# Regrouping the LoRA units into quads on every second group, with one PSUM pair for their results, a lead of five, and the split, copy and wait schedule reworked to match

A Trainium2 kernel in raw Bass, reviewed for correctness before it was run.

## The reference

~~~python
import numpy as np
import jax
import jax.numpy as jnp
def _softmax(x, axis=-1):
    return jax.nn.softmax(x, axis=axis)
def _gelu(x):
    return jax.nn.gelu(x, approximate=True)
def _silu(x):
    return jax.nn.silu(x)
def _sigmoid(x):
    return jax.nn.sigmoid(x)
def _layernorm(x, axis=-1, eps=1e-05):
    m = jnp.mean(x, axis=axis, keepdims=True)
    v = jnp.var(x, axis=axis, keepdims=True)
    return (x - m) / jnp.sqrt(v + eps)
def _scatter_add(tgt, idx, src, axis=0):
    return tgt.at[idx].add(src)
def _segment_sum(src, seg, n):
    return jax.ops.segment_sum(src, seg, n)
kernel_name = 'mk_adaln_ffn_d1_seqx_r4_86e2f0'
def setup_inputs(seed: int=0):
    np.random.seed(seed)
    _w = jnp.asarray
    def _rec_inputs():
        import jax
        import jax.numpy as jnp
        _rk = jax.random.key(seed)
        x = -7.109e-05 + 0.9999 * jax.random.normal(jax.random.fold_in(_rk, 1), (8, 256, 1024), jnp.float32)
        _lenS = 256 - jax.random.randint(jax.random.fold_in(_rk, 7), (8,), 0, max(1, 256 // 4) + 1, jnp.int32)
        _lenS2 = 256 - jax.random.randint(jax.random.fold_in(_rk, 8), (8,), 0, max(1, 256 // 4) + 1, jnp.int32)
        itok_B_0_15 = jax.random.randint(jax.random.fold_in(_rk, 11), (8,), 0, 16, jnp.int32)
        return (x, itok_B_0_15)
    x, itok_B_0_15 = _rec_inputs()
    def _L0_cond_setup():
        import jax, jax.numpy as jnp
        import numpy as np
        MAX_LORAS = 16
        IN, OUT = (1024, 1024)
        B, S = (8, 512)
        key = jax.random.key(seed)
        k1, k2, k3 = jax.random.split(key, 3)
        x = jax.random.normal(k1, (B, S, IN), dtype=jnp.float32)
        adapter_ids = jax.random.randint(k2, (B,), 0, MAX_LORAS)
        weight = jax.random.normal(k3, (MAX_LORAS, OUT, IN), dtype=jnp.float32) * 0.02
        return {'x': x, 'adapter_ids': adapter_ids, 'weight': weight}
    _L0_cond_all = _L0_cond_setup()
    _L0_cond_in = {k: v for k, v in _L0_cond_all.items() if k in ('weight',)}
    del _L0_cond_all
    def _L0_ffn_setup():
        import jax, jax.numpy as jnp
        import numpy as np
        B, L, H, Dh, M = (4, 512, 16, 64, 256)
        D = H * Dh
        key = jax.random.key(seed)
        kx, ku, kd, kp = jax.random.split(key, 4)
        x = jax.random.normal(kx, (B, L, D), dtype=jnp.float32)
        up = jax.random.normal(ku, (H, Dh, M), dtype=jnp.float32)
        down = jax.random.normal(kd, (H, M, Dh), dtype=jnp.float32)
        perm = jax.random.permutation(kp, D)
        return {'x': x, 'up': up, 'down': down, 'perm': perm}
    _L0_ffn_all = _L0_ffn_setup()
    _L0_ffn_in = {k: v for k, v in _L0_ffn_all.items() if k in ('up', 'down', 'perm')}
    del _L0_ffn_all
    return {'x': x, 'itok_B_0_15': itok_B_0_15, 'L0_cond_weight': _L0_cond_in['weight'], 'L0_ffn_up': _L0_ffn_in['up'], 'L0_ffn_down': _L0_ffn_in['down'], 'L0_ffn_perm': _L0_ffn_in['perm']}
def reference(x, itok_B_0_15, L0_cond_weight, L0_ffn_up, L0_ffn_down, L0_ffn_perm):
    import jax
    import jax.numpy as jnp
    def _L0_cond_ref(x, adapter_ids, weight):
        import jax, jax.numpy as jnp
        import numpy as np
        MAX_LORAS = 16
        IN, OUT = (1024, 1024)
        B, S = (8, 512)
        w = weight[adapter_ids]
        return jnp.einsum('bsi,boi->bso', x, w)
    def _L0_ffn_ref(x, up, down, perm):
        import jax, jax.numpy as jnp
        import numpy as np
        B, L, H, Dh, M = (4, 512, 16, 64, 256)
        D = H * Dh
        b, l, Dm = x.shape
        h, d = (up.shape[0], up.shape[1])
        unperm = jnp.argsort(perm)
        t = x.reshape(b * l, Dm)
        t = t[:, perm]
        t = t.reshape(b * l, h, d)
        t = jnp.einsum('bhd,hdm->bhm', t, up)
        t = jax.nn.gelu(t, approximate=False)
        t = jnp.einsum('bhm,hmd->bhd', t, down)
        t = t.reshape(b * l, h * d)
        t = t[:, unperm]
        out = t.reshape(b, l, Dm)
        return out
    x = x + _L0_ffn_ref(_L0_cond_ref(x, itok_B_0_15, L0_cond_weight), L0_ffn_up, L0_ffn_down, L0_ffn_perm)
    return x
_drawn_inputs = setup_inputs
def setup_inputs(seed=0):
    import zlib
    import numpy as np
    out = dict(_drawn_inputs(seed))
    spreads = {}
    factors = {}
    for name, (base, spread) in spreads.items():
        noise = np.random.default_rng([zlib.crc32(name.encode()), seed]).standard_normal(out[name].shape)
        drawn = base * np.exp(spread * noise) if base else spread * noise
        out[name] = jnp.asarray(drawn.astype(out[name].dtype))
    for name, factor in factors.items():
        out[name] = (out[name] * factor).astype(out[name].dtype)
    return out
~~~

## The kernel before

This version passed the check below.

~~~python
from contextlib import ExitStack
import numpy as np
import concourse.bass as bass
from concourse import mybir
F32 = mybir.dt.float32
F32R = mybir.dt.float32r
I32 = mybir.dt.int32
ALU = mybir.AluOpType
ACT = mybir.ActivationFunctionType
P = 128
B, S, D = 8, 256, 1024
NW = 16
H, DH, M = 16, 64, 256
KT = D // P
OU = 256
OT = OU // P
LPB = D // OU
BC = 2
CH = B // BC
TOK = BC * S
LU = BC * LPB
FU = H // 2
MT = M // P
HALF = KT // 2
NL = B * LPB
NF = CH * FU
FIRST = [(0, 1), (1, 3), (3, 5), (5, KT)]
PIECES = len(FIRST)
X_BY_ACT = 2
WARM = 4
WRAW, WS, XS = 4, 2, 2
YS, TG, SS, HS, XR = 4, 6, 2, 4, 8
PAIR, LEAD = 2, 6
L_GROUPS = NL // PAIR
PAIRS = NF // PAIR
GROUPS = PAIRS + LEAD + 1
UP_GROUPS = (4, 5)
UP_HEADS = FU // len(UP_GROUPS)
UP_AFTER, DOWN_AFTER = 7, 9
def build(nc, x_cols, x_rows, w, up, down, perm, ids, out_rows):
    y_rows = nc.dram_tensor("y_rows", [CH * D, TOK], F32, kind="Internal").ap()
    ctx = ExitStack()
    with ctx:
        def sb(name, shape, dt):
            return ctx.enter_context(nc.sbuf_tensor(name, shape, dt))
        def pb(name, shape):
            return ctx.enter_context(nc.psum_tensor(name, shape, F32))
        def sem(name):
            return ctx.enter_context(nc.semaphore(name))
        idx = sb("idx", [P, CH, FU], I32)
        w_raw = sb("w_raw", [P, WRAW, KT, OU], F32)
        w_hi = sb("w_hi", [P, WS, KT, OU], F32R)
        w_lo = sb("w_lo", [P, WS, KT, OU], F32R)
        x_raw = sb("x_raw", [P, KT, S], F32)
        x_hi = sb("x_hi", [P, XS, KT, S], F32R)
        x_lo = sb("x_lo", [P, XS, KT, S], F32R)
        up_hi = sb("up_hi", [P, FU, M], F32R)
        up_lo = sb("up_lo", [P, FU, M], F32R)
        down_sb = sb("down_sb", [P, H, MT, DH], F32)
        y_out = sb("y_out", [P, YS, OT, S], F32)
        t_raw = sb("t_raw", [P, TG, TOK], F32)
        t_hi = sb("t_hi", [P, SS, TOK], F32R)
        t_lo = sb("t_lo", [P, SS, TOK], F32R)
        hidden = sb("hidden", [P, HS, MT, 2, TOK], F32)
        rows = sb("rows", [P, XR, TOK], F32)
        ones = rows[:, 0, :]
        up_raw = hidden[:, 0, :, :, :].rearrange("p m h t -> p (m h t)").rearrange("p (f m) -> p f m", f=FU)
        ps = [pb(f"ps{i}", [P, 2, TOK]) for i in range(4)]
        perm_in = sem("perm_in")
        first_w_in = [sem(f"first_w_in{n}") for n in range(PIECES)]
        first_x_in = [sem(f"first_x_in{n}") for n in range(PIECES)]
        second_w_in = [sem(f"second_w_in{n}") for n in range(2)]
        w_in = [sem(f"w_in{i}") for i in range(WRAW)]
        x_in = sem("x_in")
        up_in = sem("up_in")
        down_in = sem("down_in")
        y_parked = [sem(f"y_parked{i}") for i in range(YS)]
        t_in = [sem(f"t_in{i}") for i in range(TG)]
        rows_in = [sem(f"rows_in{i}") for i in range(XR)]
        out_written = [sem(f"out_written{i}") for i in range(XR)]
        ones_set = sem("ones_set")
        first_w_hi = sem("first_w_hi")
        first_w_lo = sem("first_w_lo")
        first_x_hi = sem("first_x_hi")
        first_x_lo = sem("first_x_lo")
        idx_ready = sem("idx_ready")
        w_hi_done = sem("w_hi_done")
        w_lo_done = sem("w_lo_done")
        x_hi_done = sem("x_hi_done")
        x_lo_done = sem("x_lo_done")
        up_hi_done = sem("up_hi_done")
        up_lo_done = sem("up_lo_done")
        lora_done = sem("lora_done")
        y_copied = sem("y_copied")
        t_hi_done = sem("t_hi_done")
        t_lo_done = sem("t_lo_done")
        up_done = sem("up_done")
        gelu_done = sem("gelu_done")
        down_done = sem("down_done")
        added = sem("added")
        block = ctx.enter_context(nc.Block(no_gpsimd_drain=True))
        def lora_of(j):
            return range(PAIR * j, PAIR * (j + 1)) if j < L_GROUPS else range(0)
        def up_of(j):
            return range(PAIR * (j - LEAD), PAIR * (j - LEAD + 1)) if 0 <= j - LEAD < PAIRS else range(0)
        def down_of(j):
            return range(PAIR * (j - LEAD - 1), PAIR * (j - LEAD)) if 0 <= j - LEAD - 1 < PAIRS else range(0)
        def up_banks(f, m):
            j = f // PAIR + LEAD
            return ps[2 * ((j + f) % 2) + m]
        def down_bank(f):
            j = f // PAIR + LEAD + 1
            return ps[2 * (j % 2)][:, f % 2, :]
        def y_bank(g, o):
            if g == 0 and o == 1:
                return ps[0][:, 0, 0:S]
            return ps[2 * ((g // PAIR + 1) % 2) + 1][:, g % 2, o * S:(o + 1) * S]
        def y_banks(g):
            return ps[2 * ((g // PAIR + 1) % 2) + 1][:, g % 2, :].rearrange("p (o s) -> p o s", o=OT)
        def split_ahead(j):
            return L_GROUPS - 1 <= j and j + 1 - LEAD < PAIRS
        def w_landed(g):
            return 16 * (g // WRAW + (g % WRAW > 1))
        @block.sync
        def _(sp):
            def adapter_of(b):
                return sp.value_load(ids[0:1, b:b + 1], min_val=0, max_val=NW - 1)
            def w_rows(adapter, i, k):
                return w[bass.ds(adapter * LPB + i, 1), :, k, :].rearrange("a p k o -> (a p) k o")
            def load_w(g, adapter):
                if g == WRAW:
                    sp.wait_ge(first_w_lo, PIECES)
                elif g > WRAW:
                    sp.wait_ge(w_lo_done, 2 * (g - WRAW))
                sp.dma_start(w_raw[:, g % WRAW, :, :], w_rows(adapter, g % LPB, slice(0, KT))).then_inc(w_in[g % WRAW], 16)
            def load_x(b):
                if b == 1:
                    sp.wait_ge(first_x_lo, PIECES)
                else:
                    sp.wait_ge(x_lo_done, b - 1)
                sp.dma_start(x_raw[:, :, :], x_cols[b, :, :, :]).then_inc(x_in, 16)
            adapter = adapter_of(0)
            for n in range(PIECES):
                k = slice(*FIRST[n])
                sp.dma_start(w_raw[:, 0, k, :], w_rows(adapter, 0, k)).then_inc(first_w_in[n], 16)
                if n + 1 >= X_BY_ACT and n + 1 < PIECES:
                    k = slice(*FIRST[n + 1])
                    sp.dma_start(x_raw[:, k, :], x_cols[0, :, k, :]).then_inc(first_x_in[n + 1], 16)
            for n in range(2):
                k = slice(n * HALF, (n + 1) * HALF)
                sp.dma_start(w_raw[:, 1, k, :], w_rows(adapter, 1, k)).then_inc(second_w_in[n], 16)
            for g in range(2, NL):
                if g % LPB == 0:
                    adapter = adapter_of(g // LPB)
                load_w(g, adapter)
                if g % LPB == 3 and g // LPB + 1 < B:
                    load_x(g // LPB + 1)
                if g == UP_AFTER:
                    sp.dma_start(up_raw[:, :, :], up).then_inc(up_in, 16)
                if g == DOWN_AFTER:
                    sp.dma_start(down_sb[:, :, :, :], down).then_inc(down_in, 16)
        @block.gpsimd
        def _(pool):
            pool.dma_start(idx[:, 0, :], perm).then_inc(perm_in, 16)
            pool.wait_ge(perm_in, 16)
            for chunk in range(1, CH):
                nc.gpsimd.tensor_scalar(idx[:, chunk, :], idx[:, 0, :], D * chunk, None, ALU.add).then_inc(idx_ready, 1)
            pool.wait_ge(idx_ready, CH - 1)
            def rows_of(f):
                return bass.IndirectOffsetOnAxis(ap=idx[:, f // FU, f % FU:f % FU + 1], axis=0)
            def gather_t(f):
                chunk = f // FU
                if f % FU == 0:
                    for s in range(YS):
                        pool.wait_ge(y_parked[s], 16 * (LU // YS) * (chunk + 1))
                if f >= TG:
                    pool.wait_ge(t_lo_done, f - TG + 1)
                nc.gpsimd.indirect_dma_start(t_raw[:, f % TG, :], None, y_rows[0:D * (chunk + 1), :],
                                             rows_of(f)).then_inc(t_in[f % TG], 16)
            def gather_rows(f):
                if f >= XR:
                    pool.wait_ge(out_written[f % XR], 16 * (f // XR))
                nc.gpsimd.indirect_dma_start(rows[:, f % XR, :], None, x_rows, rows_of(f)).then_inc(rows_in[f % XR], 16)
            def scatter(f):
                pool.wait_ge(added, f + 1)
                nc.gpsimd.indirect_dma_start(out_rows, rows_of(f), rows[:, f % XR, :], None).then_inc(out_written[f % XR], 16)
            for p in range(-2, PAIRS + 2):
                for f in (2 * p - 4, 2 * p - 3):
                    if 0 <= f:
                        scatter(f)
                for f in (2 * p + 4, 2 * p + 5):
                    if f < NF:
                        gather_t(f)
                for f in (2 * p + 2, 2 * p + 3):
                    if 0 <= f < NF:
                        gather_rows(f)
            for s in range(XR):
                pool.wait_ge(out_written[s], 16 * ((NF - 1 - s) // XR + 1))
        @block.scalar
        def _(act):
            def w_high(g):
                if g == 1:
                    act.wait_ge(second_w_in[0], 16)
                else:
                    act.wait_ge(w_in[g % WRAW], w_landed(g))
                if g >= WS:
                    act.wait_ge(lora_done, g - WS + 1)
                for n in range(2):
                    k = slice(n * HALF, (n + 1) * HALF)
                    if g == 1 and n == 1:
                        act.wait_ge(second_w_in[1], 16)
                    nc.scalar.activation(w_hi[:, g % WS, k, :], w_raw[:, g % WRAW, k, :], ACT.Copy).then_inc(w_hi_done, 1)
            def x_high(b):
                act.wait_ge(x_in, 16 * b)
                if b >= XS:
                    act.wait_ge(lora_done, LPB * (b - XS + 1))
                nc.scalar.activation(x_hi[:, b % XS, :, :], x_raw[:, :, :], ACT.Copy).then_inc(x_hi_done, 1)
            def up_high(n):
                f = slice(n * UP_HEADS, (n + 1) * UP_HEADS)
                act.wait_ge(up_in, 16)
                nc.scalar.activation(up_hi[:, f, :], up_raw[:, f, :], ACT.Copy).then_inc(up_hi_done, 1)
            def y_copy(g):
                act.wait_ge(lora_done, g + 1)
                if g >= YS:
                    act.wait_ge(y_parked[g % YS], 16 * (g // YS))
                if g == 0:
                    nc.scalar.activation(y_out[:, 0, 0, :], y_bank(0, 0), ACT.Copy)
                    nc.scalar.activation(y_out[:, 0, 1, :], y_bank(0, 1), ACT.Copy).then_inc(y_copied, 1)
                else:
                    nc.scalar.activation(y_out[:, g % YS, :, :], y_banks(g), ACT.Copy).then_inc(y_copied, 1)
            def y_park(g):
                row = (g // LU) * D + (g % LPB) * OU
                tok = (g // LPB % BC) * S
                act.wait_ge(y_copied, g + 1)
                act.dma_start(y_rows[row:row + OU, tok:tok + S].rearrange("(o p) s -> p o s", o=OT),
                              y_out[:, g % YS, :, :]).then_inc(y_parked[g % YS], 16)
            def t_high(f):
                act.wait_ge(t_in[f % TG], 16 * (f // TG + 1))
                if f >= SS:
                    act.wait_ge(up_done, MT * (f - SS + 1))
                nc.scalar.activation(t_hi[:, f % SS, :], t_raw[:, f % TG, :], ACT.Copy).then_inc(t_hi_done, 1)
            def gelu(f):
                if f == 0:
                    act.wait_ge(up_lo_done, len(UP_GROUPS))
                if f >= HS:
                    act.wait_ge(down_done, f - HS + 1)
                for m in range(MT):
                    act.wait_ge(up_done, MT * f + m + 1)
                    nc.scalar.activation(hidden[:, f % HS, m, :, :], up_banks(f, m)[:, :, :], ACT.Gelu).then_inc(gelu_done, 1)
            for n in range(X_BY_ACT):
                k = slice(*FIRST[n])
                act.dma_start(x_raw[:, k, :], x_cols[0, :, k, :]).then_inc(first_x_in[n], 16)
            def first_x_high(n):
                k = slice(*FIRST[n])
                act.wait_ge(first_x_in[n], 16)
                nc.scalar.activation(x_hi[:, 0, k, :], x_raw[:, k, :], ACT.Copy).then_inc(first_x_hi, 1)
            def first_w_high(n):
                k = slice(*FIRST[n])
                act.wait_ge(first_w_in[n], 16)
                nc.scalar.activation(w_hi[:, 0, k, :], w_raw[:, 0, k, :], ACT.Copy).then_inc(first_w_hi, 1)
            for n in range(X_BY_ACT):
                first_x_high(n)
            first_w_high(0)
            for n in range(1, PIECES):
                if n >= X_BY_ACT:
                    first_x_high(n)
                first_w_high(n)
            w_high(1)
            for j in range(GROUPS):
                if j < L_GROUPS:
                    for f in up_of(j):
                        t_high(f)
                    y_copy(PAIR * j)
                    y_park(PAIR * j)
                    if j + 1 < L_GROUPS:
                        w_high(PAIR * (j + 1))
                    if PAIR * j % LPB == 0 and PAIR * j // LPB + 1 < B:
                        x_high(PAIR * j // LPB + 1)
                    if j in UP_GROUPS:
                        up_high(UP_GROUPS.index(j))
                    y_copy(PAIR * j + 1)
                    y_park(PAIR * j + 1)
                for f in up_of(j):
                    gelu(f)
                    if split_ahead(j):
                        t_high(f + PAIR)
                if j + 1 < L_GROUPS:
                    w_high(PAIR * (j + 1) + 1)
        @block.vector
        def _(dve):
            def w_low(g):
                for n in range(2):
                    k = slice(n * HALF, (n + 1) * HALF)
                    dve.wait_ge(w_hi_done, 2 * (g - 1) + n + 1)
                    nc.vector.tensor_tensor(w_lo[:, g % WS, k, :], w_raw[:, g % WRAW, k, :],
                                            w_hi[:, g % WS, k, :].bitcast(F32), ALU.subtract).then_inc(w_lo_done, 1)
            def x_low(b):
                dve.wait_ge(x_hi_done, b)
                nc.vector.tensor_tensor(x_lo[:, b % XS, :, :], x_raw[:, :, :], x_hi[:, b % XS, :, :].bitcast(F32),
                                        ALU.subtract).then_inc(x_lo_done, 1)
            def up_low(n):
                f = slice(n * UP_HEADS, (n + 1) * UP_HEADS)
                dve.wait_ge(up_hi_done, n + 1)
                nc.vector.tensor_tensor(up_lo[:, f, :], up_raw[:, f, :], up_hi[:, f, :].bitcast(F32),
                                        ALU.subtract).then_inc(up_lo_done, 1)
            def t_low(f):
                dve.wait_ge(t_hi_done, f + 1)
                nc.vector.tensor_tensor(t_lo[:, f % SS, :], t_raw[:, f % TG, :], t_hi[:, f % SS, :].bitcast(F32),
                                        ALU.subtract).then_inc(t_lo_done, 1)
            def add_x(f):
                dve.wait_ge(rows_in[f % XR], 16 * (f // XR + 1))
                dve.wait_ge(down_done, f + 1)
                nc.vector.tensor_tensor(rows[:, f % XR, :], down_bank(f), rows[:, f % XR, :], ALU.add).then_inc(added, 1)
            def first_x_low(n):
                k = slice(*FIRST[n])
                dve.wait_ge(first_x_hi, n + 1)
                nc.vector.tensor_tensor(x_lo[:, 0, k, :], x_raw[:, k, :], x_hi[:, 0, k, :].bitcast(F32),
                                        ALU.subtract).then_inc(first_x_lo, 1)
            def first_w_low(n):
                k = slice(*FIRST[n])
                dve.wait_ge(first_w_hi, n + 1)
                nc.vector.tensor_tensor(w_lo[:, 0, k, :], w_raw[:, 0, k, :], w_hi[:, 0, k, :].bitcast(F32),
                                        ALU.subtract).then_inc(first_w_lo, 1)
            nc.vector.memset(ones, 1.0).then_inc(ones_set, 1)
            for n in range(X_BY_ACT):
                first_x_low(n)
            first_w_low(0)
            for n in range(1, PIECES):
                if n >= X_BY_ACT:
                    first_x_low(n)
                first_w_low(n)
            for j in range(GROUPS):
                if j > 0:
                    for f in down_of(j - 1):
                        add_x(f)
                if j < L_GROUPS:
                    w_low(PAIR * j + 1)
                    for f in up_of(j):
                        t_low(f)
                    if j + 1 < L_GROUPS:
                        w_low(PAIR * (j + 1))
                    if PAIR * j % LPB == 0 and PAIR * j // LPB + 1 < B:
                        x_low(PAIR * j // LPB + 1)
                    if j in UP_GROUPS:
                        up_low(UP_GROUPS.index(j))
                if split_ahead(j):
                    for f in up_of(j):
                        t_low(f + PAIR)
            for f in down_of(GROUPS - 1):
                add_x(f)
        @block.tensor
        def _(pe):
            def warm():
                pe.wait_ge(ones_set, 1)
                for n in range(WARM):
                    nc.tensor.matmul(ps[0][:, 1, :], ones[:, 0:P], ones, start=True, stop=True)
            def first_lora_unit():
                accs = (y_bank(0, 0), y_bank(0, 1))
                for n in range(PIECES):
                    ks = range(*FIRST[n])
                    pe.wait_ge(first_x_hi, n + 1)
                    pe.wait_ge(first_w_hi, n + 1)
                    for o, acc in enumerate(accs):
                        col = slice(o * P, (o + 1) * P)
                        for k in ks:
                            nc.tensor.matmul(acc, w_hi[:, 0, k, col], x_hi[:, 0, k, :], start=(k == 0), stop=False)
                    pe.wait_ge(first_x_lo, n + 1)
                    pe.wait_ge(first_w_lo, n + 1)
                    for o, acc in enumerate(accs):
                        col = slice(o * P, (o + 1) * P)
                        for k in ks:
                            nc.tensor.matmul(acc, w_hi[:, 0, k, col], x_lo[:, 0, k, :], start=False, stop=False)
                            last = nc.tensor.matmul(acc, w_lo[:, 0, k, col], x_hi[:, 0, k, :], start=False, stop=(k == KT - 1))
                last.then_inc(lora_done, 1)
            def lora_unit(g):
                b, ws = g // LPB, g % WS
                xs = b % XS
                if g % LPB == 0:
                    pe.wait_ge(x_lo_done, b)
                if g >= 2 * PAIR:
                    pe.wait_ge(y_copied, g - 2 * PAIR + 1)
                if up_of(g // PAIR - 1):
                    pe.wait_ge(gelu_done, MT * (up_of(g // PAIR - 1)[0] + 1))
                for o in range(OT):
                    col = slice(o * P, (o + 1) * P)
                    acc = y_bank(g, o)
                    for k in range(KT):
                        if o == 0 and k % HALF == 0:
                            pe.wait_ge(w_lo_done, 2 * (g - 1) + k // HALF + 1)
                        nc.tensor.matmul(acc, w_hi[:, ws, k, col], x_hi[:, xs, k, :], start=(k == 0), stop=False)
                        nc.tensor.matmul(acc, w_hi[:, ws, k, col], x_lo[:, xs, k, :], start=False, stop=False)
                        last = nc.tensor.matmul(acc, w_lo[:, ws, k, col], x_hi[:, xs, k, :], start=False, stop=(k == KT - 1))
                last.then_inc(lora_done, 1)
            def up_unit(f):
                j, ts = f // PAIR + LEAD, f % SS
                if f == 0:
                    pe.wait_ge(up_lo_done, len(UP_GROUPS))
                    pe.wait_ge(y_copied, PAIR * j)
                pe.wait_ge(t_lo_done, f + 1)
                if f % PAIR == 1:
                    if f > 2 * PAIR:
                        pe.wait_ge(added, f - PAIR - 1)
                    if j < L_GROUPS:
                        pe.wait_ge(y_copied, PAIR * (j + 1))
                for m in range(MT):
                    col = slice(m * P, (m + 1) * P)
                    if f % PAIR == 0 and f > 0:
                        pe.wait_ge(gelu_done, MT * (f - 1) + m + 1)
                    if f % PAIR == 1 and f > PAIR:
                        pe.wait_ge(gelu_done, MT * (f - 3) + m + 1)
                    acc = up_banks(f, m)
                    for h in range(2):
                        own = slice(h * DH, (h + 1) * DH)
                        nc.tensor.matmul(acc[:, h, :], up_hi[own, f % FU, col], t_hi[own, ts, :], start=True, stop=False)
                    for h in range(2):
                        own = slice(h * DH, (h + 1) * DH)
                        nc.tensor.matmul(acc[:, h, :], up_hi[own, f % FU, col], t_lo[own, ts, :], start=False, stop=False)
                    for h in range(2):
                        own = slice(h * DH, (h + 1) * DH)
                        last = nc.tensor.matmul(acc[:, h, :], up_lo[own, f % FU, col], t_hi[own, ts, :], start=False, stop=True)
                    last.then_inc(up_done, 1)
            def down_unit(f):
                if f == 0:
                    pe.wait_ge(down_in, 16)
                if f % PAIR == 0:
                    j = f // PAIR + LEAD + 1
                    last_read = MT * up_of(j)[0] + 1 if up_of(j) else MT * NF
                    pe.wait_ge(gelu_done, last_read)
                acc = down_bank(f)
                for m in range(MT):
                    for h in range(2):
                        last = nc.tensor.matmul(acc[h * DH:(h + 1) * DH, :], down_sb[:, 2 * (f % FU) + h, m, :],
                                                hidden[:, f % HS, m, h, :], start=(m == 0), stop=(m == MT - 1))
                last.then_inc(down_done, 1)
            warm()
            for j in range(GROUPS):
                for g in lora_of(j):
                    if g == 0:
                        first_lora_unit()
                    else:
                        lora_unit(g)
                for f in up_of(j):
                    up_unit(f)
                for f in down_of(j):
                    down_unit(f)
def kernel(x, itok_B_0_15, L0_cond_weight, L0_ffn_up, L0_ffn_down, L0_ffn_perm):
    import concourse.bacc as bacc
    from concourse.bass_utils import run_bass_kernel_spmd
    x, w = np.asarray(x), np.asarray(L0_cond_weight)
    up, down = np.asarray(L0_ffn_up), np.asarray(L0_ffn_down)
    perm, ids = np.asarray(L0_ffn_perm), np.asarray(itok_B_0_15)
    arrays = {
        "x_cols": x.reshape(B, S, KT, P).transpose(0, 3, 2, 1),
        "x_rows": x.reshape(CH, BC, S, D).transpose(0, 3, 1, 2).reshape(CH * D, TOK),
        "w": w.reshape(NW * LPB, OU, KT, P).transpose(0, 3, 2, 1),
        "up": up.reshape(FU, 2, DH, M).transpose(1, 2, 0, 3).reshape(P, FU, M),
        "down": down.reshape(H, MT, P, DH).transpose(2, 0, 1, 3),
        "perm": perm.reshape(FU, P).T,
        "ids": ids.reshape(1, B),
    }
    arrays = {n: np.ascontiguousarray(a) for n, a in arrays.items()}
    nc = bacc.Bacc("TRN2", target_bir_lowering=False, num_devices=1)
    aps = [nc.dram_tensor(n, a.shape, mybir.dt.from_np(a.dtype), kind="ExternalInput").ap() for n, a in arrays.items()]
    out = nc.dram_tensor("out_rows", [CH * D, TOK], F32, kind="ExternalOutput").ap()
    build(nc, *aps, out)
    got = run_bass_kernel_spmd(nc, [arrays], core_ids=[0]).results[0]["out_rows"]
    return got.reshape(CH, D, BC, S).transpose(0, 2, 3, 1).reshape(B, S, D)
~~~

## The change

The LoRA matmul units now run four at a time in the even groups, all four accumulating into the two banks of `ps[3]`, instead of two per group over alternating banks. The up-projection starts one group earlier (`LEAD` 5), and the splitting of `up` moves to groups 2 and 4. In groups without LoRA work the split of `t` is done one group ahead, right after the GELUs, so TensorE finds its operands ready. The waits on `y_copied` and `gelu_done` are rewritten for the new bank reuse.

~~~diff
--- before.py
+++ after.py
@@ -29,13 +29,13 @@
 X_BY_ACT = 2
 WARM = 4
 WRAW, WS, XS = 4, 2, 2
 YS, TG, SS, HS, XR = 4, 6, 2, 4, 8
-PAIR, LEAD = 2, 6
+PAIR, LEAD, QUAD = 2, 5, 4
 L_GROUPS = NL // PAIR
 PAIRS = NF // PAIR
 GROUPS = PAIRS + LEAD + 1
-UP_GROUPS = (4, 5)
+UP_GROUPS = (2, 4)
 UP_HEADS = FU // len(UP_GROUPS)
 UP_AFTER, DOWN_AFTER = 7, 9
 def build(nc, x_cols, x_rows, w, up, down, perm, ids, out_rows):
     y_rows = nc.dram_tensor("y_rows", [CH * D, TOK], F32, kind="Internal").ap()
@@ -99,9 +99,9 @@
         down_done = sem("down_done")
         added = sem("added")
         block = ctx.enter_context(nc.Block(no_gpsimd_drain=True))
         def lora_of(j):
-            return range(PAIR * j, PAIR * (j + 1)) if j < L_GROUPS else range(0)
+            return range(PAIR * j, PAIR * j + QUAD) if j % 2 == 0 and j < L_GROUPS else range(0)
         def up_of(j):
             return range(PAIR * (j - LEAD), PAIR * (j - LEAD + 1)) if 0 <= j - LEAD < PAIRS else range(0)
         def down_of(j):
             return range(PAIR * (j - LEAD - 1), PAIR * (j - LEAD)) if 0 <= j - LEAD - 1 < PAIRS else range(0)
@@ -113,13 +113,13 @@
             return ps[2 * (j % 2)][:, f % 2, :]
         def y_bank(g, o):
             if g == 0 and o == 1:
                 return ps[0][:, 0, 0:S]
-            return ps[2 * ((g // PAIR + 1) % 2) + 1][:, g % 2, o * S:(o + 1) * S]
+            return ps[3][:, g % 2, o * S:(o + 1) * S]
         def y_banks(g):
-            return ps[2 * ((g // PAIR + 1) % 2) + 1][:, g % 2, :].rearrange("p (o s) -> p o s", o=OT)
+            return ps[3][:, g % 2, :].rearrange("p (o s) -> p o s", o=OT)
         def split_ahead(j):
-            return L_GROUPS - 1 <= j and j + 1 - LEAD < PAIRS
+            return not lora_of(j + 1) and up_of(j + 1)
         def w_landed(g):
             return 16 * (g // WRAW + (g % WRAW > 1))
         @block.sync
         def _(sp):
@@ -266,27 +266,26 @@
                     first_x_high(n)
                 first_w_high(n)
             w_high(1)
             for j in range(GROUPS):
-                if j < L_GROUPS:
+                if lora_of(j):
+                    if j // 2 + 1 < B:
+                        x_high(j // 2 + 1)
                     for f in up_of(j):
                         t_high(f)
-                    y_copy(PAIR * j)
-                    y_park(PAIR * j)
-                    if j + 1 < L_GROUPS:
-                        w_high(PAIR * (j + 1))
-                    if PAIR * j % LPB == 0 and PAIR * j // LPB + 1 < B:
-                        x_high(PAIR * j // LPB + 1)
+                    for g in lora_of(j):
+                        y_copy(g)
+                        y_park(g)
+                        if g % QUAD < 3 and g + 2 < NL:
+                            w_high(g + 2)
                     if j in UP_GROUPS:
                         up_high(UP_GROUPS.index(j))
-                    y_copy(PAIR * j + 1)
-                    y_park(PAIR * j + 1)
                 for f in up_of(j):
                     gelu(f)
                     if split_ahead(j):
                         t_high(f + PAIR)
-                if j + 1 < L_GROUPS:
-                    w_high(PAIR * (j + 1) + 1)
+                if j % 2 == 1 and lora_of(j + 1):
+                    w_high(lora_of(j + 1)[1])
         @block.vector
         def _(dve):
             def w_low(g):
                 for n in range(2):
@@ -332,16 +331,17 @@
             for j in range(GROUPS):
                 if j > 0:
                     for f in down_of(j - 1):
                         add_x(f)
-                if j < L_GROUPS:
-                    w_low(PAIR * j + 1)
+                if lora_of(j):
+                    w_low(lora_of(j)[1])
+                    if j // 2 + 1 < B:
+                        x_low(j // 2 + 1)
                     for f in up_of(j):
                         t_low(f)
-                    if j + 1 < L_GROUPS:
-                        w_low(PAIR * (j + 1))
-                    if PAIR * j % LPB == 0 and PAIR * j // LPB + 1 < B:
-                        x_low(PAIR * j // LPB + 1)
+                    for g in lora_of(j):
+                        if g % QUAD < 3 and g + 2 < NL:
+                            w_low(g + 2)
                     if j in UP_GROUPS:
                         up_low(UP_GROUPS.index(j))
                 if split_ahead(j):
                     for f in up_of(j):
@@ -376,12 +376,13 @@
                 b, ws = g // LPB, g % WS
                 xs = b % XS
                 if g % LPB == 0:
                     pe.wait_ge(x_lo_done, b)
-                if g >= 2 * PAIR:
-                    pe.wait_ge(y_copied, g - 2 * PAIR + 1)
-                if up_of(g // PAIR - 1):
-                    pe.wait_ge(gelu_done, MT * (up_of(g // PAIR - 1)[0] + 1))
+                j = QUAD * (g // QUAD) // PAIR
+                if g >= 2:
+                    pe.wait_ge(y_copied, g - 1)
+                if g % QUAD < 2 and up_of(j - 1):
+                    pe.wait_ge(gelu_done, MT * (up_of(j - 1)[0] + 1))
                 for o in range(OT):
                     col = slice(o * P, (o + 1) * P)
                     acc = y_bank(g, o)
                     for k in range(KT):
@@ -394,15 +395,15 @@
             def up_unit(f):
                 j, ts = f // PAIR + LEAD, f % SS
                 if f == 0:
                     pe.wait_ge(up_lo_done, len(UP_GROUPS))
-                    pe.wait_ge(y_copied, PAIR * j)
+                    pe.wait_ge(y_copied, lora_of(j - 1)[-1] + 1)
                 pe.wait_ge(t_lo_done, f + 1)
                 if f % PAIR == 1:
                     if f > 2 * PAIR:
                         pe.wait_ge(added, f - PAIR - 1)
-                    if j < L_GROUPS:
-                        pe.wait_ge(y_copied, PAIR * (j + 1))
+                    if lora_of(j):
+                        pe.wait_ge(y_copied, lora_of(j)[-1] + 1)
                 for m in range(MT):
                     col = slice(m * P, (m + 1) * P)
                     if f % PAIR == 0 and f > 0:
                         pe.wait_ge(gelu_done, MT * (f - 1) + m + 1)
~~~

## The check

The check is the build for the chip, then a run in the instruction-level simulator with its race detector on. The run must end, and the outputs must be finite and agree with the reference within bounds. The ways it can end:

A. it passes
B. a data race: two accesses to the same memory (SBUF, PSUM or DRAM) that nothing orders, a PSUM bank conflict among them
C. a semaphore race: a wait that different increments can meet, or an increment or clear that is not ordered with a wait and can change what the wait sees
D. deadlock or hang: instructions wait on each other for ever, whether the build finds the cycle, the simulator stops, or the run times out
E. NaN or inf turns up in an output or on the way
F. wrong values: finite, but they differ from the reference by more than the check allows
G. a read of memory that was never written or still holds another tile's data, or an access out of bounds
H. the build refuses the kernel: no space, an operand or instruction that the hardware rules do not allow, or a check of the builder such as low-precision accumulation
I. the chip stops the program with an error

## The review, before the run

Trips: `lora_of(j)` is non-empty for j = 0, 2, …, 14 and gives 2j..2j+3. `up_of(j)` is non-empty for j = 5..20, and `down_of(j)` for j = 6..21.

**PSUM.** The skill page on PSUM says engines must be kept apart by bank and quadrant, so each reuse was checked at that level.
- LoRA unit g writes bank g%2 of `ps[3]`. Unit g-2 must have been copied out, and `pe.wait_ge(y_copied, g - 1)` says exactly that. Unit 0's second half is in `ps[0][:, 0]` and the warm-up is in `ps[0][:, 1]`. Safe.
- A quad at even j follows the even f of group j-1, whose m=1 half sits in `ps[3]`. `gelu_done >= MT * (up_of(j - 1)[0] + 1)` covers it.
- The odd f at even j writes `ps[2]` and `ps[3]`. It waits for `lora_of(j)[-1] + 1` copies, for the GELU of f-3, and for `added >= f - 3`. These cover the quad, the previous up result and `down_of(j-1)`. Safe.
- Up f=0 waits for `lora_of(4)[-1] + 1` = 12 copies. Safe.
- Down units use `ps[0]` or `ps[2]` behind the GELU of `up_of(j)[0]`, m=0. Safe.

**Weights and x.** ACT issues `w_high` as 1; 2, 3, 4; 5; 6, 7, 8; 9; and so on, ending at 31. DVE's `w_low` follows the same order, so `2 * (g - 1) + n + 1` stays right. `w_high(g)` waits `lora_done >= g - 1`, which also protects `w_lo` through `w_hi_done`. `x_high(b)` at the head of group 2(b-1) needs `lora_done >= 4(b-1)`, which the previous quad has reached. SP's `load_x(b)` needs `x_lo_done >= b-1`, issued one quad earlier. Safe.

**y path.** Each slot has one DMA in flight, and `gather_t` waits for 32 per slot per chunk. Chunk 0 comes from groups 0 and 2, before group 5. Safe.

**up split.** `up_high` in groups 2 and 4 is fed by the DMA after `load_w(7)`, and `gelu(0)` waits for both `up_lo` parts before overwriting `hidden[:, 0]`. Safe.

**t split: the place that deserves the least trust.** `t_high(f)` and `t_low(f)` are issued in two places only. One is `for f in up_of(j)` inside `if lora_of(j):`, which means even j. The other is `t_high(f + PAIR)` (on DVE, `t_low(f + PAIR)`) inside a loop over `up_of(j)`, when `split_ahead(j)` holds.

- j=4: `lora_of(4)` is 8..11, but `up_of(4)` is empty because 4-5 < 0. `split_ahead(4)` is true, yet the loop that would issue f+PAIR runs over the empty `up_of(4)`. Nothing is issued.
- j=5: `up_of(5)` is (0, 1), but `lora_of(5)` is empty, so the first place is skipped. `split_ahead(5)` is false because `lora_of(6)` is 12..15.
- j=6: the first calls are for f=2 and 3; split-ahead then gives 4 and 5.

So `t_high(0)`, `t_high(1)`, `t_low(0)` and `t_low(1)` do not exist in any instruction stream. With `LEAD` 6 the first up group was even and below `L_GROUPS`, so the old code issued them. An odd `LEAD` needs a prologue in group 4.

What each engine does:
- TensorE reaches `up_unit(0)` in group 5, passes the `up_lo_done` and `y_copied >= 12` waits, then waits `t_lo_done >= 1`.
- ACT in group 5 is inside `gelu(0)`, waiting `up_done >= 1` from that same `up_unit(0)`. Its `w_high(13)` comes after.
- DVE goes on to group 6 and stops in `w_low(13)`, waiting `w_hi_done >= 25`; the count is 24 after `w_high(12)`. Its first `t_low`, for f=2, comes later still and needs `t_hi_done >= 3`.
- Pool stops in `gather_t(6)` on `t_lo_done >= 1`. SP stops in `load_w(17)` on `w_lo_done >= 26`.

No engine can move. Nothing before this point shows an unordered access or an unwritten read, and the Python indexing (`lora_of(4)[-1]`, `lora_of(j + 1)[1]`) is in range, so the stall comes first.

Chances: A 2%, B 2%, C 1%, D 92%, E 0.5%, F 1%, G 0.5%, H 0.8%, I 0.2%.

Forecast: D

## The result

The version deadlocked.

~~~text
DeadlockException: Deadlock detected!
simulate(): machine quiescent with 56 timeline(s) still parked — deadlock:
  core 0 I-1496: parked on SemWait { wait: SyncWait { sync_type: semaphore, id: 150, ant_name: Some("w_hi_done"), wait_mode: sem_ge_imm, wait_value: Some(25), wait_reg: None }, receive_overhead_ns: 7 }
  core 0 I-1498: parked on DeviceAcquire { device: Engine { engine: DVE, component: WAIT_STAGE }, role: OTHER, parts: DeviceParts { mask: 65535, mode: 0 } }
  core 0 I-1500: parked on DeviceAcquire { device: Engine { engine: DVE, component: WAIT_STAGE }, role: OTHER, parts: DeviceParts { mask: 65535, mode: 0 } }
  core 0 I-1502: parked on DeviceAcquire { device: Engine { engine: DVE, component: WAIT_STAGE }, role: OTHER, parts: DeviceParts { mask: 65535, mode: 0 } }
  core 0 I-1504: parked on DeviceAcquire { device: Engine { engine: DVE, component: WAIT_STAGE }, role: OTHER, parts: DeviceParts { mask: 65535, mode: 0 } }
  core 0 I-1506: parked on DeviceAcquire { device: Engine { engine: DVE, component: WAIT_STAGE }, role: OTHER, parts: DeviceParts { mask: 65535, mode: 0 } }
  core 0 I-1508: parked on DeviceAcquire { device: Engine { engine: DVE, component: WAIT_STAGE }, role: OTHER, parts: DeviceParts { mask: 65535, mode: 0 } }
  core 0 I-1510: parked on DeviceAcquire { device: Engine { engine: DVE, component: WAIT_STAGE }, role: OTHER, parts: DeviceParts { mask: 65535, mode: 0 } }
  core 0 I-1512: parked on DeviceAcquire { device: Engine { engine: DVE, component: WAIT_STAGE }, role: OTHER, parts: DeviceParts { mask: 65535, mode: 0 } }
  core 0 I-1520: parked on DeviceAcquire { device: Engine { engine: DVE, component: ISSUE_QUEUE }, role: OTHER, parts: DeviceParts { mask: 65535, mode: 0 } }
  core 0 I-2371: parked on DeviceAcquire { device: Engine { engine: PE, component: WAIT_STAGE }, role: OTHER, parts: DeviceParts { mask: 65535, mode: 0 } }
  core 0 I-2371: parked on SemWait { wait: SyncWait { sync_type: semaphore, id: 159, ant_name: Some("t_lo_done"), wait_mode: sem_ge_imm, wait_value: Some(1), wait_reg: None }, receive_overhead_ns: 29 }
  core 0 I-2372: parked on DeviceAcquire { device: Engine { engine: PE, component: WAIT_STAGE }, role: OTHER, parts: DeviceParts { mask: 65535, mode: 0 } }
  core 0 I-2373: parked on DeviceAcquire { device: Engine { engine: PE, component: WAIT_STAGE }, role: OTHER, parts: DeviceParts { mask: 65535, mode: 0 } }
  core 0 I-2374: parked on DeviceAcquire { device: Engine { engine: PE, component: WAIT_STAGE }, role: OTHER, parts: DeviceParts {
~~~

## The repair

A later version passed the same check. Against the failing version:

~~~diff
--- before.py
+++ after.py
@@ -283,6 +283,9 @@
                     gelu(f)
                     if split_ahead(j):
                         t_high(f + PAIR)
+                if j + 1 == LEAD:
+                    for f in up_of(LEAD):
+                        t_high(f)
                 if j % 2 == 1 and lora_of(j + 1):
                     w_high(lora_of(j + 1)[1])
         @block.vector
@@ -344,8 +347,8 @@
                     if j in UP_GROUPS:
                         up_low(UP_GROUPS.index(j))
                 if split_ahead(j):
-                    for f in up_of(j):
-                        t_low(f + PAIR)
+                    for f in up_of(j + 1):
+                        t_low(f)
             for f in down_of(GROUPS - 1):
                 add_x(f)
         @block.tensor
~~~

## Which parts matter

Each of these was run through the same check:

- only the part of the repair at lines 286 to 286 (from `if j % 2 == 1 and lora_of(j + 1):`) of the failing version: deadlocked, as before
- only the part of the repair at lines 347 to 348 (from `for f in up_of(j):`) of the failing version: deadlocked, as before

## Why

The fault is that the first pair of `t` splits, f = 0 and f = 1, is issued by no engine.

**Where the splits are issued.** After the change ACT and DVE each have two places for them.
- The first is `for f in up_of(j):` inside `if lora_of(j):`, which now runs only for even j from 0 to 14.
- The second is `t_high(f + PAIR)` (on DVE `t_low(f + PAIR)`) when `split_ahead(j)` holds. Its loop runs over `up_of(j)`, the pair of the current group.

With `LEAD` 5, f = 0 and 1 belong to group 5.
- Group 5 has no LoRA quad, so the first place is skipped.
- In group 4 `split_ahead(4)` is true, because `lora_of(5)` is empty and `up_of(5)` is not. But `up_of(4)` is empty, so the loop body never runs.
- Group 6 issues f = 2, 3 and then 4, 5. Later groups carry on to 31.

The splits cover f = 2 to 31, 30 in all. TensorE's `pe.wait_ge(t_lo_done, f + 1)` asks for up to 32, so the counts cannot meet even apart from order.

**How it stops, in code order.**
- TensorE, group 5, `up_unit(0)`: waits for `t_lo_done` 1. This is I-2371 in the message.
- ACT, group 5, `gelu(0)`: waits for `up_done` 1, which that `up_unit(0)` would give. `w_high(13)` stands after it in the same group.
- DVE, group 6, `w_low(13)`: waits for `w_hi_done` 2 * 12 + 1 = 25. This is I-1496. ACT's twelve calls `w_high(1)` to `w_high(12)` give 24.
- DVE's first increment of `t_lo_done` would be `t_low(2)`, after `w_low(13)` in group 6.

So TensorE waits for DVE, DVE for ACT and ACT for TensorE. The DVE entries on `WAIT_STAGE` and `ISSUE_QUEUE` are instructions queued on that engine.

**The repair.** On ACT, `if j + 1 == LEAD:` issues `t_high(0)` and `t_high(1)` at the end of group 4. On DVE, the loop becomes `for f in up_of(j + 1):` with `t_low(f)`. In group 4 that yields f = 0 and 1. In every other group where `split_ahead(j)` holds, it gives the same f as before, so only group 4 changes. Both counters now start at f = 0 and reach 32, so the repair cures the fault and removes no wait.

**Both parts are needed, and the part runs agree.**
- The ACT part alone deadlocked. It brings `t_hi_done` to 2 in group 4, but no `t_low(0)` exists to raise `t_lo_done`.
- The DVE part alone deadlocked. By the code, `t_low(0)` then waits in group 4 for `t_hi_done` 1. ACT's first increment is `t_high(2)` in group 6, behind `gelu(0)`.

No line of the repair is idle. The new PSUM layout in `ps[3]`, the `y_copied` and `gelu_done` waits, and the weight and x schedule are left as they were.

**What stays open.** The message is cut off, so the parked ACT, Pool and SP instructions are not visible; their positions are read from the code. The part runs show only that they deadlocked, not where.

## On a chip

Yes, the same streams should hang on a chip: the increments are absent from the code, so no timing can supply them. The Trainium skill, in "Debugging Trainium Hangs", lists an unsatisfiable set of semaphore waits as a cause of kernel-level hangs; no chip run is shown.

## The review in hindsight

The review was right. The step that decided it was listing the only two places that issue `t_high` and `t_low`, then evaluating both at j = 4, 5 and 6 instead of trusting `split_ahead`: "`split_ahead(4)` is true, yet the loop that would issue f+PAIR runs over the empty `up_of(4)`." It then placed each engine in its stream, and two of its values, `t_lo_done` 1 and `w_hi_done` 25, are in the printed message.

There is one small flaw. It explained the earlier version with "the first up group was even and below `L_GROUPS`". Evenness played no part there: the old guard was `if j < L_GROUPS:`, which took odd groups as well. The parity condition is new and comes from `if lora_of(j):`.

The review also did not add up the totals. Thirty splits against waits of up to 32 would have shown the fault without tracing the cycle.

## What to carry to other kernels

When the groups of a software pipeline are rearranged or its lead changes, list for each stage every place that issues it, and check that together they cover each index exactly once, the first pair included. A look-ahead loop that walks the current group's items and adds an offset issues nothing for the first group, because the group before it has no items. Compare the total of increments with the largest wait on each semaphore. When a stage runs as two steps on two engines, both need the missing prologue: here either part of the repair alone still deadlocked.
